# A change to a kernel

A Trainium2 kernel in raw Bass. Each change is traced through the code before it is run; then its result is given, and at the end why.

## The inputs

From the reference program:

~~~python
kernel_name = 'mk_adj_resnorm_d2_adj_r2_572398'
_drawn_inputs = setup_inputs
def setup_inputs(seed: int=0):
    np.random.seed(seed)
    _w = jnp.asarray
    def _rec_inputs():
        import jax
        import jax.numpy as jnp
        _gk = jax.random.key(seed)
        x = -0.0002928 + 1 * jax.random.normal(jax.random.fold_in(_gk, 1), (4096, 256), jnp.float32)
        _a = jax.random.bernoulli(jax.random.fold_in(_gk, 2), 0.000488281, (4096, 4096))
        _a = jnp.logical_or(_a, jnp.eye(4096, dtype=bool))
        _af = _a.astype(jnp.float32)
        _af = _af * jax.random.uniform(jax.random.fold_in(_gk, 3), (4096, 4096), jnp.float32, 0.05, 1)
        adj = _af
        return (x, adj)
    x, adj = _rec_inputs()
    def _L0_gnn_setup():
        import jax, jax.numpy as jnp
        import numpy as np
        N = 4096
        IN_F = 256
        OUT_F = 256
        key = jax.random.key(seed)
        k1, k2, k3, k4 = jax.random.split(key, 4)
        input = jax.random.normal(k1, (N, IN_F), dtype=jnp.float32)
        adj = jax.random.uniform(k2, (N, N), dtype=jnp.float32)
        W = jax.random.normal(k3, (OUT_F, IN_F), dtype=jnp.float32) / np.sqrt(IN_F)
        b = jax.random.normal(k4, (OUT_F,), dtype=jnp.float32) * 0.01
        return {'input': input, 'adj': adj, 'W': W, 'b': b}
    _L0_gnn_all = _L0_gnn_setup()
    _L0_gnn_in = {k: v for k, v in _L0_gnn_all.items() if k in ('W', 'b')}
    del _L0_gnn_all
    def _L1_gnn_setup():
        import jax, jax.numpy as jnp
        import numpy as np
        EPS = 1e-08
        key = jax.random.key(seed)
        k1, k2, k3, k4 = jax.random.split(key, 4)
        N, IN, OUT = (4096, 256, 256)
        x = jax.random.normal(k1, (N, IN), dtype=jnp.float32)
        adj = jax.random.uniform(k2, (N, N), dtype=jnp.float32)
        W = jax.random.normal(k3, (OUT, IN), dtype=jnp.float32) * (1.0 / np.sqrt(IN))
        b = jax.random.normal(k4, (OUT,), dtype=jnp.float32) * 0.01
        return {'x': x, 'adj': adj, 'W': W, 'b': b}
    _L1_gnn_all = _L1_gnn_setup()
    _L1_gnn_in = {k: v for k, v in _L1_gnn_all.items() if k in ('W', 'b')}
    del _L1_gnn_all
    return {'x': x, 'adj': adj, 'L0_gnn_W': _L0_gnn_in['W'], 'L0_gnn_b': _L0_gnn_in['b'], 'L1_gnn_W': _L1_gnn_in['W'], 'L1_gnn_b': _L1_gnn_in['b']}
def setup_inputs(seed=0):
    import zlib
    import numpy as np
    out = dict(_drawn_inputs(seed))
    spreads = {}
    factors = {'L0_gnn_b': 6.01, 'L1_gnn_b': 8.0}
    for name, (base, spread) in spreads.items():
        noise = np.random.default_rng([zlib.crc32(name.encode()), seed]).standard_normal(out[name].shape)
        drawn = base * np.exp(spread * noise) if base else spread * noise
        out[name] = jnp.asarray(drawn.astype(out[name].dtype))
    for name, factor in factors.items():
        out[name] = (out[name] * factor).astype(out[name].dtype)
    return out
~~~

## The kernel

This version passes the check below. Parts that the changes do not touch are left out, as marked.

~~~python
from contextlib import ExitStack
import concourse.bass as bass
from concourse import mybir
F32 = mybir.dt.float32
F32R = mybir.dt.float32r
ALU = mybir.AluOpType
ACT = mybir.ActivationFunctionType
P = 128
N = 4096
F = 256
LAYERS = 2
FH = F // P
WIDE = 512
ROWS = N // WIDE
IB = WIDE // P
JB = 4
CH = N // P // JB
RAW = 4
SPLIT = 2
LN_EPS = 1e-5
DEG_EPS = 1e-8
EARLY = 3
WARM = 9
SQUARE = 32
PART = WIDE // 2
QUADS = P // SQUARE
assert SPLIT <= EARLY < RAW and CH % RAW == 0 and CH % SPLIT == 0 and IB == JB
def same(g, n):
    return isinstance(g, int) and g == n
def graph_layers(nc, x, adj_t, w_t, biases, deg_turned, out):
    out_v = out.rearrange("(r b p) f -> r p b f", p=P, b=IB)
    with ExitStack() as ctx:
        def sb(name, shape, dt=F32):
            return ctx.enter_context(nc.sbuf_tensor(name, shape, dt))
        def psum(name, shape):
            return ctx.enter_context(nc.psum_tensor(name, shape, F32))
        def sem(name):
            return ctx.enter_context(nc.semaphore(name))
# ... lines 39 to 44 left out
        deg_acc = sb("deg_acc", [P, JB * WIDE])
# ... lines 46 to 48 left out
        w_hi = sb("w_hi", [P, LAYERS, FH * F], F32R)
        w_lo = sb("w_lo", [P, LAYERS, FH * F], F32R)
        bias = sb("bias", [P, LAYERS, F])
        summed = sb("summed", [P, IB, F])
        done = sb("done", [P, IB, F])
        w_raw = done[:, :, :].rearrange("p (l h) o -> p l (h o)", l=LAYERS)
        deg_quad = sb("deg_quad", [P, QUADS, IB])
        deg_four = sb("deg_four", [P, QUADS, IB])
        deg = sb("deg", [P, IB])
        eps = sb("eps", [P, 2])
        stats = sb("stats", [P, IB, 6])
        mean_var = sb("mean_var", [P, IB, 2])
        root = sb("root", [P, 2, IB])
        rstd = sb("rstd", [P, IB])
        shift = sb("shift", [P, IB])
        dis = sb("dis", [P, N // P])
        gathered = psum("gathered", [P, 2, FH * WIDE])
        lin = psum("lin", [P, IB, F])
        raw_loaded = [sem(f"raw_loaded{s}") for s in range(RAW)]
# ... lines 68 to 70 left out
        w_loaded = sem("w_loaded")
# ... lines 72 to 74 left out
        lo_ready = sem("lo_ready")
# ... lines 76 to 84 left out
        w_hi_ready = sem("w_hi_ready")
        w_lo_ready = sem("w_lo_ready")
        constants_ready = sem("constants_ready")
        deg_added = sem("deg_added")
        deg_folded = sem("deg_folded")
        deg_part_ready = sem("deg_part_ready")
        deg_quad_ready = sem("deg_quad_ready")
        deg_stored = sem("deg_stored")
        deg_returned = sem("deg_returned")
        deg_ready = sem("deg_ready")
        gath_hi_ready = sem("gath_hi_ready")
        gath_lo_ready = sem("gath_lo_ready")
# ... lines 97 to 115 left out
        block_done = sem("block_done")
        last_done = sem("last_done")
        last_lin = [lin[:, 0, :], lin[:, 2, :], gathered[:, 0, 0:F], gathered[:, 0, WIDE:WIDE + F]]
        parts = [(0, 0), (0, 1), (1, 0), (1, 1)]
        def part(i, h):
            return slice(h * WIDE + i * PART, h * WIDE + (i + 1) * PART)
        def half(t, s, h, n):
            return t[:, s, h * n:(h + 1) * n]
        def piece_ready(engine, of_pieces, of_chunks, q):
            if q % JB < JB - 1:
                engine.wait_ge(of_pieces, q - q // JB + 1)
            else:
                engine.wait_ge(of_chunks, q // JB + 1)
        with nc.Block() as block:
            @block.sync
            def _(sp):
                def load_chunk(g, row, k):
                    sp.dma_start(raw[:, k % RAW, :].rearrange("p (j i) -> p j i", j=JB),
                                 adj_t[row, k]).then_inc(raw_loaded[k % RAW], 16)
                def return_degrees(g):
                    sp.wait_ge(deg_quad_ready, g + 1)
                    sp.dma_start(deg_turned, deg_quad[:, :, :]).then_inc(deg_stored, 16)
                    sp.wait_ge(deg_stored, 16 * (g + 1))
                    for m in range(QUADS):
                        sp.dma_start(deg_four[m * SQUARE:(m + 1) * SQUARE, :, :],
                                     deg_turned[:, m, :].rearrange("(q r) b -> r q b", q=QUADS)
                                     ).then_inc(deg_returned, 16)
                def load_row_layer0(g):
                    for k in range(CH):
                        before = k - RAW
                        if before >= 1:
                            sp.wait_ge(deg_added, (CH - 1) * g + before)
                        elif before == 0:
                            sp.wait_ge(deg_added, (CH - 1) * g + 1)
                        else:
                            sp.wait_ge(deg_added, (CH - 1) * (g - 1) + before + CH)
                        load_chunk(g, g, k)
                        if k == RAW - 1:
                            return_degrees(g - 1)
                def load_row_layer1(g, store):
                    for k in range(CH):
                        sp.wait_ge(lo_ready, CH * g + k - RAW + 1)
                        load_chunk(g, g - ROWS, k)
                        if store and k == 1:
                            store_row(g - 2)
                def store_row(g):
                    sp.wait_ge(rows_done, g + 1)
                    sp.dma_start(out_v[g - ROWS], done[:, :, :]).then_inc(out_stored, 16)
                def load_piece(q):
                    k, j = divmod(q, JB)
                    sp.dma_start(half(raw, k, j, WIDE), adj_t[0, k, :, j, :]).then_inc(piece_loaded[q], 16)
                load_piece(0)
                sp.dma_start(rows[:, 1, :], x[:, 1, :]).then_inc(x_first_loaded[1], 16)
                load_piece(1)
                sp.dma_start(rows[:, 2:JB, :], x[:, 2:JB, :]).then_inc(x_loaded[0], 16)
                load_piece(2)
                load_piece(3)
                for k in range(1, CH):
                    blocks = slice(k * JB, (k + 1) * JB)
                    sp.dma_start(rows[:, blocks, :], x[:, blocks, :]).then_inc(x_loaded[k], 16)
                    if k < EARLY:
                        for q in range(k * JB, (k + 1) * JB):
                            load_piece(q)
                        continue
                    if k >= RAW:
                        sp.wait_ge(deg_added, max(k - RAW, 1))
                    load_chunk(0, 0, k)
                    if k == 5:
                        sp.dma_start(w_raw, w_t.rearrange("l p h o -> p l (h o)")).then_inc(w_loaded, 16)
                        sp.dma_start(bias[:, :, :], biases.partition_broadcast(P)).then_inc(bias_loaded, 16)
                with sp.Fori(1, ROWS) as g:
                    load_row_layer0(g)
                for k in range(CH):
                    if k < RAW:
                        sp.wait_ge(deg_added, (CH - 1) * (ROWS - 1) + k - RAW + CH)
                    else:
                        sp.wait_ge(lo_ready, CH * ROWS + k - RAW + 1)
                    load_chunk(ROWS, 0, k)
                    if k == RAW - 1:
                        return_degrees(ROWS - 1)
                load_row_layer1(ROWS + 1, store=False)
                with sp.Fori(ROWS + 2, 2 * ROWS) as g:
                    load_row_layer1(g, store=True)
                store_row(2 * ROWS - 2)
                for b in range(2):
                    sp.wait_ge(block_done, b + 1)
                    sp.dma_start(out_v[ROWS - 1, :, b, :], done[:, b, :]).then_inc(out_stored, 16)
                sp.wait_ge(last_done, 1)
                sp.dma_start(out_v[ROWS - 1, :, 3, :], done[:, 3, :]).then_inc(out_stored, 16)
                sp.wait_ge(out_stored, 16 * (ROWS - 1 + IB))
            @block.scalar
            def _(act):
                def split_chunk(g, k):
                    act.wait_ge(raw_loaded[k % RAW], 16 * (CH // RAW * g + k // RAW + (k % RAW >= EARLY)))
                    if not (isinstance(g, int) and CH * g + k < SPLIT):
                        act.wait_ge(hi_used, CH * g + k - SPLIT + 1)
                        act.wait_ge(lo_ready, CH * g + k - SPLIT + 1)
                    nc.scalar.copy(adj_hi[:, k % SPLIT, :], raw[:, k % RAW, :]).then_inc(hi_ready, 1)
                def split_gathered(g):
                    act.wait_ge(chunk_used, CH * (g + 1))
                    if not same(g, 0):
                        act.wait_ge(lin_ready, IB * g)
                    nc.scalar.copy(gath_hi[:, :], gathered[:, g % 2, :]).then_inc(gath_hi_ready, 1)
                def normalise(g, row, layer):
                    act.wait_ge(shift_ready, g + 1)
                    if layer == 1 and not same(g, ROWS):
                        act.wait_ge(out_stored, 16 * (g - ROWS))
                    for b in range(IB):
                        into = rows[:, row * IB + b, :] if layer == 0 else done[:, b, :]
                        last = nc.scalar.activation(into, summed[:, b, :], ACT.Identity,
                                                    bias=shift[:, b:b + 1], scale=rstd[:, b:b + 1])
                    last.then_inc(rows_done, 1)
                def roots(g, layer):
                    act.wait_ge(row_moments, IB * (g + 1))
                    if layer == 0:
                        nc.scalar.activation(root[:, 1, :], deg[:, :], ACT.Sqrt, bias=eps[:, 1:2])
                    nc.scalar.activation(root[:, 0, :], mean_var[:, :, 1], ACT.Sqrt,
                                         bias=eps[:, 0:1]).then_inc(root_ready, 1)
                def row(g, layer, first=False):
                    at_roots, at_normalise = (7, 7) if first else (5, 6)
                    for k in range(CH):
                        if k == 1:
                            split_gathered(g - 1)
                        split_chunk(g, k)
                        if k == at_roots:
                            roots(g - 1, layer)
                        if k == at_normalise:
                            normalise(g - 1, g - 1 - layer * ROWS, layer)
                def split_w(layer):
                    nc.scalar.copy(w_hi[:, layer, :], w_raw[:, layer, :]).then_inc(w_hi_ready, 1)
                act.dma_start(rows[:, 0, :], x[:, 0, :]).then_inc(x_first_loaded[0], 16)
                for q in range(EARLY * JB):
                    k, j = divmod(q, JB)
                    if q > 0:
                        if q < 2:
                            act.wait_ge(x_first_loaded[q], 16)
                        else:
                            act.wait_ge(x_loaded[k], 16)
                        feat = nc.scalar.copy(feat_hi[:, q, :], rows[:, q, :])
                    act.wait_ge(piece_loaded[q], 16)
                    if k >= SPLIT and j == 0:
                        act.wait_ge(hi_used, k - SPLIT + 1)
                        act.wait_ge(lo_ready, k - SPLIT + 1)
                    adjacency = nc.scalar.copy(half(adj_hi, k % SPLIT, j, WIDE), half(raw, k, j, WIDE))
                    if j < JB - 1:
# ... lines 261 to 264 left out
                for k in range(EARLY, CH):
                    act.wait_ge(x_loaded[k], 16)
                    blocks = slice(k * JB, (k + 1) * JB)
                    nc.scalar.copy(feat_hi[:, blocks, :], rows[:, blocks, :]).then_inc(feat_hi_ready, 1)
                    split_chunk(0, k)
                    if k == 6:
                        act.wait_ge(w_loaded, 16)
                        split_w(0)
                act.wait_ge(constants_ready, 1)
                row(1, 0, first=True)
                with act.Fori(2, ROWS) as g:
                    row(g, 0)
                for k in range(CH):
                    if k == 1:
                        split_gathered(ROWS - 1)
                    if k == 7:
                        normalise(ROWS - 1, ROWS - 1, 0)
                    act.wait_ge(rows_done, k + 1)
                    act.wait_ge(chunk_used, CH * (ROWS - 1) + k + 1)
                    for j in range(k * JB, (k + 1) * JB):
                        last = nc.scalar.activation(feat_hi[:, j, :], rows[:, j, :], ACT.Copy,
                                                    scale=dis[:, j:j + 1])
                    last.then_inc(feat_hi_ready, 1)
                    split_chunk(ROWS, k)
                    if k == 2:
                        split_w(1)
                    if k == 6:
                        roots(ROWS - 1, 0)
                row(ROWS + 1, 1)
                with act.Fori(ROWS + 2, 2 * ROWS) as g:
                    row(g, 1)
                g = 2 * ROWS - 1
                act.wait_ge(lin_ready, IB * g)
                def split_part(q):
                    act.wait_ge(part_summed, q + 1)
                    nc.scalar.copy(gath_hi[:, part(*parts[q])],
                                   gathered[:, g % 2, part(*parts[q])]).then_inc(part_hi_ready, 1)
                def end_root_of(b):
                    act.wait_ge(end_moments, b + 1)
                    nc.scalar.activation(root[:, 0, b:b + 1], mean_var[:, b, 1:2], ACT.Sqrt,
                                         bias=eps[:, 0:1]).then_inc(end_root, 1)
                def end_normalise(b):
                    act.wait_ge(end_shift, b + 1)
                    nc.scalar.activation(done[:, b, :], summed[:, b, :], ACT.Identity,
                                         bias=shift[:, b:b + 1], scale=rstd[:, b:b + 1]).then_inc(block_done, 1)
                split_part(0)
                split_part(1)
                split_part(2)
                act.wait_ge(out_stored, 16 * (ROWS - 1))
                end_root_of(0)
                split_part(3)
# ... lines 316 to 320 left out
                end_normalise(2)
                act.wait_ge(block_done, 3)
                act.dma_start(out_v[ROWS - 1, :, 2, :], done[:, 2, :]).then_inc(out_stored, 16)
            @block.vector
            def _(dve):
                def split_chunk(g, k):
                    dve.wait_ge(hi_ready, CH * g + k + 1)
                    if not (isinstance(g, int) and CH * g + k < SPLIT):
                        dve.wait_ge(chunk_used, CH * g + k - SPLIT + 1)
                    nc.vector.tensor_tensor(adj_lo[:, k % SPLIT, :], raw[:, k % RAW, :],
                                            adj_hi[:, k % SPLIT, :].bitcast(F32),
                                            ALU.subtract).then_inc(lo_ready, 1)
                def add_degrees(g, k):
                    if k == 1:
                        if not same(g, 0):
                            dve.wait_ge(deg_part_ready, g)
                        nc.vector.tensor_tensor(deg_acc[:, :], raw[:, 0, :], raw[:, 1, :],
                                                ALU.add).then_inc(deg_added, 1)
                    elif k > 1:
                        dve.wait_ge(deg_added, (CH - 1) * g + k - 1)
                        nc.vector.tensor_tensor(deg_acc[:, :], deg_acc[:, :], raw[:, k % RAW, :],
                                                ALU.add).then_inc(deg_added, 1)
                def fold_degrees(g):
                    dve.wait_ge(deg_added, (CH - 1) * (g + 1))
                    nc.vector.tensor_tensor(deg_acc[:, 0:2 * WIDE], deg_acc[:, 0:2 * WIDE],
                                            deg_acc[:, 2 * WIDE:4 * WIDE], ALU.add).then_inc(deg_folded, 1)
                    dve.wait_ge(deg_folded, g + 1)
                    if not same(g, 0):
                        dve.wait_ge(deg_quad_ready, g)
                    nc.vector.tensor_tensor(deg_part[:, :], deg_acc[:, 0:WIDE],
                                            deg_acc[:, WIDE:2 * WIDE], ALU.add).then_inc(deg_part_ready, 1)
                def turn_degrees(g):
                    dve.wait_ge(deg_part_ready, g + 1)
                    if not same(g, 0):
                        dve.wait_ge(deg_ready, g)
                    nc.vector.tensor_reduce(deg_quad[:, :, :].rearrange("p m b -> p b m"),
                                            deg_part[:, :].rearrange("p (b m s) -> p b m s", b=IB, m=QUADS),
                                            mybir.AxisListType.X, ALU.add,
                                            apply_transpose=True).then_inc(deg_quad_ready, 1)
                def sum_degrees(g):
                    dve.wait_ge(deg_returned, 16 * QUADS * (g + 1))
                    if not same(g, 0):
                        dve.wait_ge(root_ready, g)
                    nc.vector.tensor_reduce(deg[:, :], deg_four[:, :, :].rearrange("p q b -> p b q"),
                                            mybir.AxisListType.X, ALU.add).then_inc(deg_ready, 1)
                def split_gathered(g):
                    dve.wait_ge(gath_hi_ready, g + 1)
                    nc.vector.tensor_tensor(gath_lo[:, :], gathered[:, g % 2, :], gath_hi[:, :].bitcast(F32),
                                            ALU.subtract).then_inc(gath_lo_ready, 1)
                def sum_rows(g, row, layer, blocks):
                    if blocks[0] == 0 and not same(g, 0):
                        dve.wait_ge(rows_done, g)
                    if blocks[0] == 0 and layer == 0:
                        dve.wait_ge(deg_ready, g + 1)
                    for b in blocks:
                        dve.wait_ge(lin_ready, IB * g + b + 2 - b % 2)
                        if layer == 0:
                            nc.vector.scalar_tensor_tensor(
                                summed[:, b, :], bias[:, 0, :], deg[:, b:b + 1], lin[:, b, :],
                                ALU.mult, ALU.add).then_inc(lin_read, 1)
                        else:
                            nc.vector.scalar_tensor_tensor(
                                summed[:, b, :], lin[:, b, :], dis[:, bass.ds(row * IB + b, 1)],
                                rows[:, row * IB + b, :], ALU.mult, ALU.add).then_inc(lin_read, 1)
                    for b in blocks:
                        dve.wait_ge(lin_read, IB * g + b + 1)
                        other = rows[:, row * IB + b, :] if layer == 0 else bias[:, 1, :]
                        nc.vector.tensor_tensor(summed[:, b, :], summed[:, b, :], other,
                                                ALU.add).then_inc(row_summed, 1)
                    for b in blocks:
                        dve.wait_ge(row_summed, IB * g + b + 1)
                        nc.vector.bn_stats(stats[:, b, :], summed[:, b, :]).then_inc(row_stats, 1)
                def stats_written(g):
                    dve.wait_ge(row_stats, IB * (g + 1))
                def moments(g):
                    for b in range(IB):
                        nc.vector.bn_aggr(mean_var[:, b, :], stats[:, b, :]).then_inc(row_moments, 1)
                def scales(g, row, layer):
                    dve.wait_ge(root_ready, g + 1)
                    if layer == 0:
                        nc.vector.reciprocal(dis[:, bass.ds(row * IB, IB)], root[:, 1, :])
                    nc.vector.reciprocal(rstd[:, :], root[:, 0, :]).then_inc(rstd_ready, 1)
                    dve.wait_ge(rstd_ready, g + 1)
                    nc.vector.scalar_tensor_tensor(shift[:, :], mean_var[:, :, 0], -1.0, rstd[:, :],
                                                   ALU.mult, ALU.mult).then_inc(shift_ready, 1)
                def row(g, layer, features=False, first=False):
                    degrees = layer == 0
                    behind = features or first
                    sums, at_moments, at_scales = (2, 3), 4, 5
                    if first:
                        sums, at_moments, at_scales = (3, 5), 6, 7
                    elif features:
                        sums, at_moments, at_scales = (3, 4), 5, 6
                    for k in range(CH):
                        if features:
                            split_features(k)
                        if k == at_moments:
                            stats_written(g - 1)
                        split_chunk(g, k)
                        if k == 0 and degrees and not behind:
                            add_degrees(g - 1, CH - 1)
                            fold_degrees(g - 1)
                            turn_degrees(g - 1)
                        if k == 0:
                            split_gathered(g - 1)
                        if k == 0 and first:
                            add_degrees(g - 1, CH - 2)
                        if k == 1 and behind:
                            add_degrees(g - 1, CH - 1)
                            fold_degrees(g - 1)
                            turn_degrees(g - 1)
                        if k == at_scales:
                            scales(g - 1, g - 1 - layer * ROWS, layer)
                        if k > 0 and degrees and not features:
                            add_degrees(g, k - 1)
                        if k == sums[0]:
                            if degrees:
                                sum_degrees(g - 1)
                            sum_rows(g - 1, g - 1 - layer * ROWS, layer, range(0, IB // 2))
                        if k == sums[1]:
                            sum_rows(g - 1, g - 1 - layer * ROWS, layer, range(IB // 2, IB))
                        if k == at_moments:
                            moments(g - 1)
                def split_features(k):
                    dve.wait_ge(feat_hi_ready, CH + k + 1)
                    for j in range(k * JB, (k + 1) * JB):
                        last = nc.vector.scalar_tensor_tensor(
                            feat_lo[:, j, :], rows[:, j, :], dis[:, j:j + 1], feat_hi[:, j, :].bitcast(F32),
                            ALU.mult, ALU.subtract)
                    last.then_inc(feat_lo_ready, 1)
                nc.vector.memset(gath_lo[:, 0:WIDE].bitcast(F32), 1.0).then_inc(warm_ready, 1)
                nc.vector.memset(eps[:, 0:1], LN_EPS)
                nc.vector.memset(eps[:, 1:2], DEG_EPS).then_inc(constants_ready, 1)
# ... lines 454 to 456 left out
                for q in range(EARLY * JB):
# ... lines 458 to 466 left out
                    adjacency = nc.vector.tensor_tensor(half(adj_lo, k % SPLIT, j, WIDE), half(raw, k, j, WIDE),
                                                        half(adj_hi, k % SPLIT, j, WIDE).bitcast(F32), ALU.subtract)
                    feat.then_inc(piece_feat_lo_ready if j < JB - 1 else feat_lo_ready, 1)
                    adjacency.then_inc(piece_lo_ready if j < JB - 1 else lo_ready, 1)
                def split_w(layer):
                    dve.wait_ge(w_hi_ready, layer + 1)
                    nc.vector.tensor_tensor(w_lo[:, layer, :], w_raw[:, layer, :], w_hi[:, layer, :].bitcast(F32),
                                            ALU.subtract).then_inc(w_lo_ready, 1)
                def split_x(k):
                    blocks = slice(k * JB, (k + 1) * JB)
                    dve.wait_ge(feat_hi_ready, k + 1)
                    nc.vector.tensor_tensor(feat_lo[:, blocks, :], rows[:, blocks, :],
                                            feat_hi[:, blocks, :].bitcast(F32),
                                            ALU.subtract).then_inc(feat_lo_ready, 1)
                added_with = {3: 2, 5: 3, 6: 4}
                add_degrees(0, 1)
                split_x(EARLY)
                for k in range(EARLY, CH):
                    split_chunk(0, k)
                    if k in added_with:
                        add_degrees(0, added_with[k])
                    if k < CH - 1:
                        split_x(k + 1)
                add_degrees(0, CH - 3)
                split_w(0)
                dve.wait_ge(bias_loaded, 16)
                row(1, 0, first=True)
                with dve.Fori(2, ROWS) as g:
                    row(g, 0)
                row(ROWS, 0, features=True)
                split_w(1)
                row(ROWS + 1, 1)
# ... lines 499 to 505 left out
                def split_part(q):
                    dve.wait_ge(part_hi_ready, q + 1)
                    nc.vector.tensor_tensor(gath_lo[:, part(*parts[q])], gathered[:, g % 2, part(*parts[q])],
                                            gath_hi[:, part(*parts[q])].bitcast(F32),
                                            ALU.subtract).then_inc(part_lo_ready, 1)
                def end_sum(b):
                    dve.wait_ge(lin_ready, IB * g + b + 1)
                    nc.vector.scalar_tensor_tensor(
                        summed[:, b, :], last_lin[b], dis[:, N // P - IB + b:N // P - IB + b + 1],
                        rows[:, N // P - IB + b, :], ALU.mult, ALU.add).then_inc(end_summed, 1)
                def end_stats_of(b):
                    dve.wait_ge(end_summed, b + 1)
                    nc.vector.bn_stats(stats[:, b, :], summed[:, b, :]).then_inc(end_stats, 1)
                def end_moments_of(b):
                    dve.wait_ge(end_stats, b + 1)
                    nc.vector.bn_aggr(mean_var[:, b, :], stats[:, b, :]).then_inc(end_moments, 1)
                def end_rstd_of(b):
                    dve.wait_ge(end_root, b + 1)
                    nc.vector.reciprocal(rstd[:, b:b + 1], root[:, 0, b:b + 1]).then_inc(end_rstd, 1)
                def end_shift_of(b):
                    dve.wait_ge(end_rstd, b + 1)
                    nc.vector.scalar_tensor_tensor(shift[:, b:b + 1], mean_var[:, b, 0:1], -1.0,
                                                   rstd[:, b:b + 1], ALU.mult, ALU.mult).then_inc(end_shift, 1)
# ... lines 529 to 554 left out
                dve.wait_ge(end_shift, 4)
                nc.vector.tensor_scalar(done[:, 3, :], summed[:, 3, :], rstd[:, 3:4], shift[:, 3:4],
                                        ALU.mult, ALU.add).then_inc(last_done, 1)
            @block.tensor
            def _(pe):
                def product(parity, h, k, j, feat, adjacency, start=False, stop=False):
                    return nc.tensor.matmul(half(gathered, parity, h, WIDE), half(feat, k * JB + j, h, P),
                                            half(adjacency, k % SPLIT, j, WIDE), start=start, stop=stop)
                def chunk(g, parity, k):
                    pe.wait_ge(hi_ready, CH * g + k + 1)
# ... lines 565 to 574 left out
                    last.then_inc(hi_used, 1)
                    pe.wait_ge(lo_ready, CH * g + k + 1)
                    for j in range(JB):
                        for h in range(FH):
                            last = product(parity, h, k, j, feat_hi, adj_lo, stop=(k == CH - 1 and j == JB - 1))
                    last.then_inc(chunk_used, 1)
                def linear_half(b, h, layer, into):
                    columns = slice(h * WIDE + b * P, h * WIDE + (b + 1) * P)
                    for gath, w in ((gath_hi, w_hi), (gath_hi, w_lo), (gath_lo, w_hi)):
                        last = nc.tensor.matmul(into, gath[:, columns], half(w, layer, h, F),
                                                start=(h == 0 and gath is gath_hi and w is w_hi),
                                                stop=(h == FH - 1 and gath is gath_lo))
                    return last
                def linear(g, layer, into):
                    for b in range(IB):
                        for h in range(FH):
                            last = linear_half(b, h, layer, into[b])
                        last.then_inc(lin_ready, 1)
                def finish(g, layer):
                    if same(g, 0):
                        pe.wait_ge(w_lo_ready, 1)
                    else:
                        pe.wait_ge(lin_read, IB * g)
                    pe.wait_ge(gath_hi_ready, g + 1)
                    pe.wait_ge(gath_lo_ready, g + 1)
                    linear(g, layer, [lin[:, b, :] for b in range(IB)])
                def row(g, parity, layer):
                    chunk(g, parity, 0)
                    finish(g - 1, layer)
                    for k in range(1, CH):
                        chunk(g, parity, k)
# ... lines 606 to 638 left out
                pe.wait_ge(hi_ready, CH * (g + 1))
                pe.wait_ge(lo_ready, CH * (g + 1))
                def product_part(q):
                    i, h = parts[q]
                    slot = (CH - 1) % SPLIT
                    for j in range(JB):
                        columns = slice(j * WIDE + i * PART, j * WIDE + (i + 1) * PART)
                        for feat, adjacency in ((feat_lo, adj_hi), (feat_hi, adj_hi), (feat_hi, adj_lo)):
                            last = nc.tensor.matmul(gathered[:, 1, part(i, h)],
                                                    half(feat, (CH - 1) * JB + j, h, P),
                                                    adjacency[:, slot, columns], start=False,
                                                    stop=(j == JB - 1 and adjacency is adj_lo),
                                                    skip_group_check=(i == 1))
                    last.then_inc(part_summed, 1)
# ... lines 653 to 669 left out
def kernel(x, adj, L0_gnn_W, L0_gnn_b, L1_gnn_W, L1_gnn_b):
    import numpy as np
    import concourse.bacc as bacc
    from concourse.bass_utils import run_bass_kernel_spmd
    adj_t = np.ascontiguousarray(
        np.asarray(adj).reshape(ROWS, WIDE, CH, JB, P).transpose(0, 2, 4, 3, 1))
    w_t = np.ascontiguousarray(np.stack(
        [np.asarray(w).T.reshape(FH, P, F).transpose(1, 0, 2) for w in (L0_gnn_W, L1_gnn_W)]))
    arrays = {
        "x": np.ascontiguousarray(np.asarray(x).reshape(N // P, P, F).transpose(1, 0, 2)), "adj_t": adj_t, "w_t": w_t,
        "biases": np.stack([np.asarray(L0_gnn_b), np.asarray(L1_gnn_b)]),
    }
    nc = bacc.Bacc("TRN2", target_bir_lowering=False, num_devices=1)
    args = [nc.dram_tensor(n, a.shape, mybir.dt.from_np(a.dtype), kind="ExternalInput").ap()
            for n, a in arrays.items()]
    deg_turned = nc.dram_tensor("deg_turned", (P, QUADS, IB), F32, kind="Internal").ap()
    out = nc.dram_tensor("out", (N, F), F32, kind="ExternalOutput").ap()
# ... lines 687 to 690 left out
~~~

## The check

Each version is built for the chip and then run in the instruction-level simulator with its race detector on. The run must end, and the outputs must be finite and agree with the reference within bounds. A version can fail by a data race, a semaphore race, a deadlock, NaN or inf, wrong values, a read of memory that it has not written, or a refusal by the build. The simulator fills memory that was never written with NaN and refuses most reads of bytes that still belong to an earlier tile. The race detector takes semaphore waits and drains, with what follows from them, as order. Queue order serves between TensorE's matmuls and transposes, except in the row-tile case below; on another engine it does not order a compute instruction's write after an earlier compute instruction's read, whatever the distance. It also counts as data races, when nothing orders them, two engines on one PSUM bank and 32-partition quadrant, reads included; two matmuls from different row tiles of one tiling mode into one bank and quadrant; and two Pool instructions in which different Q7 cores both read or both write the same 16 partitions, the cores being counted from each operand's start partition. A wait on an engine's compute instruction covers its earlier compute instructions. Most reads of SBUF or PSUM bytes last written under another tensor's name are refused, padding included.

## Change 1, to the kernel above

~~~diff
--- before.py
+++ after.py
@@ -20,14 +20,17 @@
 LN_EPS = 1e-5
 DEG_EPS = 1e-8
 EARLY = 3
+GATE = 4
 WARM = 9
 SQUARE = 32
 PART = WIDE // 2
 QUADS = P // SQUARE
+STRIP = N // QUADS
+STRIPS = IB * QUADS
 assert SPLIT <= EARLY < RAW and CH % RAW == 0 and CH % SPLIT == 0 and IB == JB
 def same(g, n):
     return isinstance(g, int) and g == n
-def graph_layers(nc, x, adj_t, w_t, biases, deg_turned, out):
+def graph_layers(nc, x, adj_t, adj_first, w_t, biases, deg_turned, out):
     out_v = out.rearrange("(r b p) f -> r p b f", p=P, b=IB)
     with ExitStack() as ctx:
         def sb(name, shape, dt=F32):
@@ -54,6 +57,8 @@
         w_raw = done[:, :, :].rearrange("p (l h) o -> p l (h o)", l=LAYERS)
         deg_quad = sb("deg_quad", [P, QUADS, IB])
         deg_four = sb("deg_four", [P, QUADS, IB])
+        deg_cols = sb("deg_cols", [P, QUADS, IB])
+        strip_raw = sb("strip_raw", [P, 2, STRIP])
         deg = sb("deg", [P, IB])
         eps = sb("eps", [P, 2])
         stats = sb("stats", [P, IB, 6])
@@ -85,6 +90,8 @@
         w_hi_ready = sem("w_hi_ready")
         w_lo_ready = sem("w_lo_ready")
         constants_ready = sem("constants_ready")
+        strip_loaded = [sem(f"strip_loaded{d}") for d in range(STRIPS)]
+        strip_summed = sem("strip_summed")
         deg_added = sem("deg_added")
         deg_folded = sem("deg_folded")
         deg_part_ready = sem("deg_part_ready")
@@ -119,6 +126,10 @@
         parts = [(0, 0), (0, 1), (1, 0), (1, 1)]
         def part(i, h):
             return slice(h * WIDE + i * PART, h * WIDE + (i + 1) * PART)
+        strip_at = [0, 1, 2, 3, 4] + [(d - 5) % 3 for d in range(5, STRIPS)]
+        def strip(d):
+            return (strip_raw[:, 0, :], strip_raw[:, 1, :], summed[:, :, :].rearrange("p b f -> p (b f)"),
+                    deg_acc[:, 0:STRIP], deg_acc[:, STRIP:2 * STRIP])[strip_at[d]]
         def half(t, s, h, n):
             return t[:, s, h * n:(h + 1) * n]
         def piece_ready(engine, of_pieces, of_chunks, q):
@@ -133,24 +144,23 @@
                     sp.dma_start(raw[:, k % RAW, :].rearrange("p (j i) -> p j i", j=JB),
                                  adj_t[row, k]).then_inc(raw_loaded[k % RAW], 16)
                 def return_degrees(g):
-                    sp.wait_ge(deg_quad_ready, g + 1)
+                    sp.wait_ge(deg_quad_ready, g)
                     sp.dma_start(deg_turned, deg_quad[:, :, :]).then_inc(deg_stored, 16)
-                    sp.wait_ge(deg_stored, 16 * (g + 1))
+                    sp.wait_ge(deg_stored, 16 * g)
                     for m in range(QUADS):
                         sp.dma_start(deg_four[m * SQUARE:(m + 1) * SQUARE, :, :],
                                      deg_turned[:, m, :].rearrange("(q r) b -> r q b", q=QUADS)
                                      ).then_inc(deg_returned, 16)
                 def load_row_layer0(g):
                     for k in range(CH):
-                        before = k - RAW
-                        if before >= 1:
-                            sp.wait_ge(deg_added, (CH - 1) * g + before)
-                        elif before == 0:
-                            sp.wait_ge(deg_added, (CH - 1) * g + 1)
+                        if k >= RAW:
+                            sp.wait_ge(deg_added, (CH - 1) * (g - 1) + max(k - RAW, 1))
+                        elif same(g, 1):
+                            sp.wait_ge(lo_ready, CH + k - RAW + 1)
                         else:
-                            sp.wait_ge(deg_added, (CH - 1) * (g - 1) + before + CH)
+                            sp.wait_ge(deg_added, (CH - 1) * (g - 2) + k - RAW + CH)
                         load_chunk(g, g, k)
-                        if k == RAW - 1:
+                        if k == RAW - 1 and not same(g, 1):
                             return_degrees(g - 1)
                 def load_row_layer1(g, store):
                     for k in range(CH):
@@ -178,16 +188,17 @@
                             load_piece(q)
                         continue
                     if k >= RAW:
-                        sp.wait_ge(deg_added, max(k - RAW, 1))
+                        sp.wait_ge(lo_ready, k - RAW + 1)
                     load_chunk(0, 0, k)
-                    if k == 5:
+                    if k == CH - 1:
                         sp.dma_start(w_raw, w_t.rearrange("l p h o -> p l (h o)")).then_inc(w_loaded, 16)
                         sp.dma_start(bias[:, :, :], biases.partition_broadcast(P)).then_inc(bias_loaded, 16)
-                with sp.Fori(1, ROWS) as g:
+                load_row_layer0(1)
+                with sp.Fori(2, ROWS) as g:
                     load_row_layer0(g)
                 for k in range(CH):
                     if k < RAW:
-                        sp.wait_ge(deg_added, (CH - 1) * (ROWS - 1) + k - RAW + CH)
+                        sp.wait_ge(deg_added, (CH - 1) * (ROWS - 2) + k - RAW + CH)
                     else:
                         sp.wait_ge(lo_ready, CH * ROWS + k - RAW + 1)
                     load_chunk(ROWS, 0, k)
@@ -231,12 +242,20 @@
                         nc.scalar.activation(root[:, 1, :], deg[:, :], ACT.Sqrt, bias=eps[:, 1:2])
                     nc.scalar.activation(root[:, 0, :], mean_var[:, :, 1], ACT.Sqrt,
                                          bias=eps[:, 0:1]).then_inc(root_ready, 1)
+                def sum_strips(strips):
+                    for d in strips:
+                        act.wait_ge(strip_loaded[d], 16)
+                        nc.scalar.activation(strip(d), strip(d), ACT.Copy,
+                                             accum_out=deg_cols[:, d % QUADS, d // QUADS:d // QUADS + 1]
+                                             ).then_inc(strip_summed, 1)
                 def row(g, layer, first=False):
                     at_roots, at_normalise = (7, 7) if first else (5, 6)
                     for k in range(CH):
                         if k == 1:
                             split_gathered(g - 1)
                         split_chunk(g, k)
+                        if first and k < 5:
+                            sum_strips(range(6 + 2 * k, 8 + 2 * k))
                         if k == at_roots:
                             roots(g - 1, layer)
                         if k == at_normalise:
@@ -267,9 +286,13 @@
                     blocks = slice(k * JB, (k + 1) * JB)
                     nc.scalar.copy(feat_hi[:, blocks, :], rows[:, blocks, :]).then_inc(feat_hi_ready, 1)
                     split_chunk(0, k)
+                    if k == 5:
+                        sum_strips([0])
                     if k == 6:
-                        act.wait_ge(w_loaded, 16)
-                        split_w(0)
+                        sum_strips([1, 2])
+                act.wait_ge(w_loaded, 16)
+                split_w(0)
+                sum_strips([3, 4, 5])
                 act.wait_ge(constants_ready, 1)
                 row(1, 0, first=True)
                 with act.Fori(2, ROWS) as g:
@@ -277,8 +300,6 @@
                 for k in range(CH):
                     if k == 1:
                         split_gathered(ROWS - 1)
-                    if k == 7:
-                        normalise(ROWS - 1, ROWS - 1, 0)
                     act.wait_ge(rows_done, k + 1)
                     act.wait_ge(chunk_used, CH * (ROWS - 1) + k + 1)
                     for j in range(k * JB, (k + 1) * JB):
@@ -288,8 +309,10 @@
                     split_chunk(ROWS, k)
                     if k == 2:
                         split_w(1)
+                    if k == 5:
+                        roots(ROWS - 1, 0)
                     if k == 6:
-                        roots(ROWS - 1, 0)
+                        normalise(ROWS - 1, ROWS - 1, 0)
                 row(ROWS + 1, 1)
                 with act.Fori(ROWS + 2, 2 * ROWS) as g:
                     row(g, 1)
@@ -332,36 +355,40 @@
                                             ALU.subtract).then_inc(lo_ready, 1)
                 def add_degrees(g, k):
                     if k == 1:
-                        if not same(g, 0):
-                            dve.wait_ge(deg_part_ready, g)
+                        if same(g, 1):
+                            dve.wait_ge(strip_summed, 5)
+                        else:
+                            dve.wait_ge(deg_part_ready, g - 1)
                         nc.vector.tensor_tensor(deg_acc[:, :], raw[:, 0, :], raw[:, 1, :],
                                                 ALU.add).then_inc(deg_added, 1)
                     elif k > 1:
-                        dve.wait_ge(deg_added, (CH - 1) * g + k - 1)
+                        dve.wait_ge(deg_added, (CH - 1) * (g - 1) + k - 1)
                         nc.vector.tensor_tensor(deg_acc[:, :], deg_acc[:, :], raw[:, k % RAW, :],
                                                 ALU.add).then_inc(deg_added, 1)
                 def fold_degrees(g):
-                    dve.wait_ge(deg_added, (CH - 1) * (g + 1))
+                    dve.wait_ge(deg_added, (CH - 1) * g)
                     nc.vector.tensor_tensor(deg_acc[:, 0:2 * WIDE], deg_acc[:, 0:2 * WIDE],
                                             deg_acc[:, 2 * WIDE:4 * WIDE], ALU.add).then_inc(deg_folded, 1)
-                    dve.wait_ge(deg_folded, g + 1)
-                    if not same(g, 0):
-                        dve.wait_ge(deg_quad_ready, g)
+                    dve.wait_ge(deg_folded, g)
+                    if not same(g, 1):
+                        dve.wait_ge(deg_quad_ready, g - 1)
                     nc.vector.tensor_tensor(deg_part[:, :], deg_acc[:, 0:WIDE],
                                             deg_acc[:, WIDE:2 * WIDE], ALU.add).then_inc(deg_part_ready, 1)
                 def turn_degrees(g):
-                    dve.wait_ge(deg_part_ready, g + 1)
-                    if not same(g, 0):
-                        dve.wait_ge(deg_ready, g)
+                    dve.wait_ge(deg_part_ready, g)
+                    dve.wait_ge(deg_ready, g)
                     nc.vector.tensor_reduce(deg_quad[:, :, :].rearrange("p m b -> p b m"),
                                             deg_part[:, :].rearrange("p (b m s) -> p b m s", b=IB, m=QUADS),
                                             mybir.AxisListType.X, ALU.add,
                                             apply_transpose=True).then_inc(deg_quad_ready, 1)
                 def sum_degrees(g):
-                    dve.wait_ge(deg_returned, 16 * QUADS * (g + 1))
-                    if not same(g, 0):
+                    parts = deg_cols if same(g, 0) else deg_four
+                    if same(g, 0):
+                        dve.wait_ge(strip_summed, STRIPS)
+                    else:
+                        dve.wait_ge(deg_returned, 16 * QUADS * g)
                         dve.wait_ge(root_ready, g)
-                    nc.vector.tensor_reduce(deg[:, :], deg_four[:, :, :].rearrange("p q b -> p b q"),
+                    nc.vector.tensor_reduce(deg[:, :], parts[:, :, :].rearrange("p q b -> p b q"),
                                             mybir.AxisListType.X, ALU.add).then_inc(deg_ready, 1)
                 def split_gathered(g):
                     dve.wait_ge(gath_hi_ready, g + 1)
@@ -404,43 +431,38 @@
                     nc.vector.scalar_tensor_tensor(shift[:, :], mean_var[:, :, 0], -1.0, rstd[:, :],
                                                    ALU.mult, ALU.mult).then_inc(shift_ready, 1)
                 def row(g, layer, features=False, first=False):
-                    degrees = layer == 0
-                    behind = features or first
-                    sums, at_moments, at_scales = (2, 3), 4, 5
-                    if first:
-                        sums, at_moments, at_scales = (3, 5), 6, 7
-                    elif features:
-                        sums, at_moments, at_scales = (3, 4), 5, 6
+                    degrees = layer == 0 and not first
+                    sums, at_moments, at_scales = ((5, 6), 7, 7) if first else ((2, 3), 4, 5)
                     for k in range(CH):
                         if features:
                             split_features(k)
                         if k == at_moments:
                             stats_written(g - 1)
                         split_chunk(g, k)
-                        if k == 0 and degrees and not behind:
+                        if k == 0 and degrees and not features:
                             add_degrees(g - 1, CH - 1)
                             fold_degrees(g - 1)
                             turn_degrees(g - 1)
                         if k == 0:
                             split_gathered(g - 1)
-                        if k == 0 and first:
-                            add_degrees(g - 1, CH - 2)
-                        if k == 1 and behind:
+                        if k == 0 and features:
                             add_degrees(g - 1, CH - 1)
                             fold_degrees(g - 1)
                             turn_degrees(g - 1)
-                        if k == at_scales:
-                            scales(g - 1, g - 1 - layer * ROWS, layer)
-                        if k > 0 and degrees and not features:
+                        if first and k == at_moments:
+                            moments(g - 1)
+                        if k > 0 and layer == 0 and not features:
                             add_degrees(g, k - 1)
                         if k == sums[0]:
-                            if degrees:
+                            if layer == 0:
                                 sum_degrees(g - 1)
                             sum_rows(g - 1, g - 1 - layer * ROWS, layer, range(0, IB // 2))
                         if k == sums[1]:
                             sum_rows(g - 1, g - 1 - layer * ROWS, layer, range(IB // 2, IB))
-                        if k == at_moments:
+                        if k == at_moments and not first:
                             moments(g - 1)
+                        if k == at_scales:
+                            scales(g - 1, g - 1 - layer * ROWS, layer)
                 def split_features(k):
                     dve.wait_ge(feat_hi_ready, CH + k + 1)
                     for j in range(k * JB, (k + 1) * JB):
@@ -478,16 +500,11 @@
                     nc.vector.tensor_tensor(feat_lo[:, blocks, :], rows[:, blocks, :],
                                             feat_hi[:, blocks, :].bitcast(F32),
                                             ALU.subtract).then_inc(feat_lo_ready, 1)
-                added_with = {3: 2, 5: 3, 6: 4}
-                add_degrees(0, 1)
                 split_x(EARLY)
                 for k in range(EARLY, CH):
                     split_chunk(0, k)
-                    if k in added_with:
-                        add_degrees(0, added_with[k])
                     if k < CH - 1:
                         split_x(k + 1)
-                add_degrees(0, CH - 3)
                 split_w(0)
                 dve.wait_ge(bias_loaded, 16)
                 row(1, 0, first=True)
@@ -555,6 +572,14 @@
                 dve.wait_ge(end_shift, 4)
                 nc.vector.tensor_scalar(done[:, 3, :], summed[:, 3, :], rstd[:, 3:4], shift[:, 3:4],
                                         ALU.mult, ALU.add).then_inc(last_done, 1)
+            @block.gpsimd
+            def _(pool):
+                pool.wait_ge(raw_loaded[GATE % RAW], 16 * (GATE // RAW + (GATE % RAW >= EARLY)))
+                for d in range(STRIPS):
+                    users = [e for e in range(d) if strip_at[e] == strip_at[d]]
+                    if users:
+                        pool.wait_ge(strip_summed, users[-1] + 1)
+                    pool.dma_start(strip(d), adj_first[d]).then_inc(strip_loaded[d], 16)
             @block.tensor
             def _(pe):
                 def product(parity, h, k, j, feat, adjacency, start=False, stop=False):
@@ -673,10 +698,12 @@
     from concourse.bass_utils import run_bass_kernel_spmd
     adj_t = np.ascontiguousarray(
         np.asarray(adj).reshape(ROWS, WIDE, CH, JB, P).transpose(0, 2, 4, 3, 1))
+    adj_first = np.ascontiguousarray(
+        np.asarray(adj)[:WIDE].reshape(IB, P, QUADS, STRIP).transpose(0, 2, 1, 3)).reshape(STRIPS, P, STRIP)
     w_t = np.ascontiguousarray(np.stack(
         [np.asarray(w).T.reshape(FH, P, F).transpose(1, 0, 2) for w in (L0_gnn_W, L1_gnn_W)]))
     arrays = {
-        "x": np.ascontiguousarray(np.asarray(x).reshape(N // P, P, F).transpose(1, 0, 2)), "adj_t": adj_t, "w_t": w_t,
+        "x": np.ascontiguousarray(np.asarray(x).reshape(N // P, P, F).transpose(1, 0, 2)), "adj_t": adj_t, "adj_first": adj_first, "w_t": w_t,
         "biases": np.stack([np.asarray(L0_gnn_b), np.asarray(L1_gnn_b)]),
     }
     nc = bacc.Bacc("TRN2", target_bir_lowering=False, num_devices=1)
~~~

### Trace

1. Hunks in order.
 - Constants GATE=4, STRIP=1024, STRIPS=16; a new argument `adj_first`.
 - New tensors `deg_cols` [P,4,4] and `strip_raw` [P,2,1024]; 16 semaphores `strip_loaded`, and `strip_summed`.
 - `strip_at`/`strip(d)` map strips onto `strip_raw`, `summed` and the two halves of `deg_acc`.
 - SP: `return_degrees` counts from row 1; raw slot waits are renumbered; row 0 is gated by `lo_ready`; the `w_raw` load moves to k=7; row 1 is peeled from the loop.
 - ACT: `sum_strips`; later `split_w(0)`; roots/normalise of row 7 move to k=5/6 of row 8.
 - DVE: degree counts are shifted by one row; `sum_degrees(0)` reads `deg_cols`; the `row` schedule changes; row 0 adds are removed.
 - Pool: 16 strip DMAs. Host: `adj_first`.

2. Space. The declarations of lines 39 to 44 and 46 to 48 are left out, but uses give shapes: raw 32 KiB, adj_hi and adj_lo 16 each, feat_hi, feat_lo and rows 32 each, gath_hi and gath_lo 4 each, deg_part 2. Printed: deg_acc 8, w_hi and w_lo 4 each, bias 2, summed 4, done 4. That is 196 KiB = 200704 bytes. Small tensors including `deg_cols` are about 536, and `strip_raw` adds 8192: about 209432. The Trainium skill's SBUF page gives about 208 KiB usable after the descriptor scratch, 212992. About 3.5 KiB remains on these inferred shapes.

3. Are the strip values right? `adj_first` has order (b, q, p, c), so d = 4b+q holds rows b*128+p and columns q*1024 onward. `accum_out=deg_cols[:, d % QUADS, d // QUADS:...]` lands at [p,q,b]. `sum_degrees(0)` reduces "p q b -> p b q" over q, giving deg[p,b], a full row sum, the same quantity the older path forms. All 16 columns are written for d=0..15, and `strip_summed >= 16` precedes the read. ACT's accumulator output is, by the ScalarE tables page, the sum along the free dimension; the page does not spell out the reset between instructions, but an output named per instruction for one strip is its plain use.

4. Strip slots. `strip_at` is 0,1,2,3,4,0,1,2,0,1,2,0,1,2,0,1. Pool waits: d=5 needs `strip_summed` 1, d=6 needs 2, d=7 needs 3, d=8 needs 6 (user 5), d=15 needs 13 (user 12). ACT sums in order: 0 at k=5, 1 and 2 at k=6, 3 to 5 after the loop, then pairs 6,7 up to 14,15 in row 1 at k=0..4. Every reload therefore follows the activation that read and rewrote that slot in place. Each DMA has its own semaphore, so no counts mix.

5. Can borrowed memory collide with its owner? `deg_acc` is first written by `add_degrees(1,1)`, which has `dve.wait_ge(strip_summed, 5)`; strips 3 and 4 are its only users. `summed` is used by strips 2, 7, 10 and 13; `sum_rows(0)` writes it only after `sum_degrees(0)` has waited for 16 on the same queue. Views are of the same tensors, so no foreign name appears.

6. Gate: `raw_loaded[0] >= 16*(1+0)` is the load of chunk (0,4), as chunk 0 came through pieces. The next increment of that semaphore, chunk (1,0), needs `lo_ready` 5, after chunk (0,4) was used. No ambiguity.

7. Raw slots. Row 0: k=4 waits `lo_ready` 1, k=7 waits 4; the removed adds leave ACT's copy and DVE's subtraction as readers, and the latter waited for `hi_ready`. Row 1: k=0 waits `8+0-4+1` = 5, chunk (0,4); k=3 waits 8. For k=4 and 5, `deg_added` 1 covers `add(1,1)` over slots 0 and 1; k=6 needs 2, k=7 needs 3. Row 2: k=0 needs 4, which is `add(1,4)`; k=3 needs 7, `add(1,7)`, issued in DVE's row 2 at k=0. Row 8: k=3 needs 42+7=49, `add(7,7)` in the feature row at k=0. `add(1,k)` reads chunks whose `hi_ready` DVE already awaited in `split_chunk`.

8. Does the peeled row 1 deadlock? DVE at k=2 needs five strips, done by ACT before its row 1. At k=5 it needs 16, which ACT reaches after `split_chunk(1,4)`; that needs `lo_ready` 11, DVE's chunk (1,2), and chunk (1,4) loaded on `deg_added` 1. DVE provides both at k=2. PE's `finish(0)` needs `gath_hi_ready` and `gath_lo_ready` 1; ACT provides the first at k=1, DVE the second at k=0 once that arrives. No cycle through ACT's strips 6 and 7, since past its gate Pool waits only for `strip_summed`.

9. End of row 1: DVE at k=7 awaits stats, splits, does `moments(0)`, `add(1,6)`, then `scales(0)` waits `root_ready` 1. ACT's `roots(0)` follows `split_chunk(1,7)`, which needs `lo_ready` 14, chunk (1,5). It needs `row_moments` 4, already issued by DVE before the wait. `normalise(0)` follows. `moments` is emitted once on either branch.

10. Degree round trip. Row 2: `add(1,7)`, fold with `deg_added` 7 and `deg_folded` 1, turn with `deg_part_ready` 1 and `deg_ready` 1. SP: `deg_quad_ready` 1, `deg_stored` 16, four returns; `sum_degrees(1)` at k=2 needs 64 and `root_ready` 1. Last: return(7) needs 7 and 112, the sum needs 448; rows 1 to 7 make seven trips. `deg_quad`, `deg_turned` and `deg_four` reuse are all behind `deg_ready` g, which follows the full earlier return. `add(g,1)` waits `deg_part_ready` g-1 before overwriting `deg_acc`. In `fold`, trip g=2 waits for `deg_quad_ready` 0, harmless. Overwriting `deg` waits for `root_ready` g, after ACT's read and, through `row_moments`, DVE's.

11. Feature row. DVE sums at k=2,3, moments at 4, scales at 5. ACT roots at k=5 after `split_chunk(8,5)`, needing `lo_ready` for (8,3). DVE k=5 needs ACT's features 5 and chunk 5, both before roots. Normalise at k=6 gives `rows_done` 8, which ACT itself awaits only at k=7. `dis` for row 7 precedes `shift_ready`, so its read at k=7 is ordered. Earlier scheduling in this row therefore closes.

12. `w_raw`: SP issues it after chunk (0,7); ACT then waits `w_loaded`, DVE `w_hi_ready`, PE `w_lo_ready`. ACT's strips 3 to 5 come after `split_w(0)`, so nothing loops. `bias_loaded` is still awaited before row 1.

13. Left out: the `graph_layers` call and part of PE's `chunk`; the argument order follows the `arrays` dictionary with `adj_first` third, matching the signature. Pool DMAs are same-dtype [128,1024] to SBUF, which is legal.

14. No fault was met. The riskiest new access is the borrowing of `summed` and `deg_acc` as strip buffers; `dve.wait_ge(strip_summed, STRIPS)` and `dve.wait_ge(strip_summed, 5)` close it. Residual risk is space and the accumulator's build rules. The forecast is a pass.

Verdict before the run: it passes the check (chance of passing: 84 in 100).

### Result

The version passed the check. It also gave the right result on a Trainium2 chip.

## Why change 1 passed

A near version deadlocked:

~~~text
DeadlockException: Deadlock detected!
simulate(): machine quiescent with 9 timeline(s) still parked — deadlock:
  The program has branches, so an instruction said to be still to come may never run.
  Core 0: ACT is stuck at I-387 (Activation, kernel.py:248): strip_loaded0 (Sem143) is 0 and must be >= 16. Nothing found on this core adds to it.
  Core 0: PL is stuck at I-3668 (EventSemaphore): barrier_Pool_Activation_PE_DVE_SP_gather (Sem96) is 0 and must be >= 4. SP I-3665 (Drain, just after kernel.py:215) would add 1, but comes 96 instructions after I-89, where SP is stuck; 3 more instructions would add to it.
[cut]
~~~

From that version to this one:

~~~diff
--- before.py
+++ after.py
@@ -124,11 +124,11 @@
         last_done = sem("last_done")
         last_lin = [lin[:, 0, :], lin[:, 2, :], gathered[:, 0, 0:F], gathered[:, 0, WIDE:WIDE + F]]
+        parts = [(0, 0), (0, 1), (1, 0), (1, 1)]
+        def part(i, h):
+            return slice(h * WIDE + i * PART, h * WIDE + (i + 1) * PART)
         strip_at = [0, 1, 2, 3, 4] + [(d - 5) % 3 for d in range(5, STRIPS)]
         def strip(d):
             return (strip_raw[:, 0, :], strip_raw[:, 1, :], summed[:, :, :].rearrange("p b f -> p (b f)"),
                     deg_acc[:, 0:STRIP], deg_acc[:, STRIP:2 * STRIP])[strip_at[d]]
-        parts = [(0, 0), (0, 1), (1, 0), (1, 1)]
-        def part(i, h):
-            return slice(h * WIDE + i * PART, h * WIDE + (i + 1) * PART)
         def half(t, s, h, n):
             return t[:, s, h * n:(h + 1) * n]
@@ -573,4 +573,12 @@
                 nc.vector.tensor_scalar(done[:, 3, :], summed[:, 3, :], rstd[:, 3:4], shift[:, 3:4],
                                         ALU.mult, ALU.add).then_inc(last_done, 1)
+            @block.gpsimd
+            def _(pool):
+                pool.wait_ge(raw_loaded[GATE % RAW], 16 * (GATE // RAW + (GATE % RAW >= EARLY)))
+                for d in range(STRIPS):
+                    users = [e for e in range(d) if strip_at[e] == strip_at[d]]
+                    if users:
+                        pool.wait_ge(strip_summed, users[-1] + 1)
+                    pool.dma_start(strip(d), adj_first[d]).then_inc(strip_loaded[d], 16)
             @block.tensor
             def _(pe):
~~~

The place most easily broken is the new hand-over of row 0's degrees. ACT waits at `act.wait_ge(strip_loaded[d], 16)` before each sum, and DVE waits for `strip_summed` 5 before its first write to `deg_acc`, which strips 3 and 4 borrow, and for `STRIPS` before `sum_degrees(0)`. ACT's own sums raise `strip_summed`, so both waits rest on `strip_loaded`, and only one line raises that: `pool.dma_start(strip(d), adj_first[d]).then_inc(strip_loaded[d], 16)`.

The near version has the ACT and DVE waits but no Pool block. Its message says so: ACT is stuck on `strip_loaded0`, which "is 0 and must be >= 16. Nothing found on this core adds to it." Pool is already parked at the closing barrier, which fits an engine with no body; the other parked timelines likely wait downstream of ACT. The deciding rule, from the code and the message, is that a wait needs an increment somewhere.

With the block present the chain has no cycle. Pool's gate needs 16 on `raw_loaded[0]`, first raised by chunk (0,4), and ACT's first strip comes only after `split_chunk(0, 5)`. Reloads wait only on earlier sums: strip 5 needs 1, strip 8 needs 6, strip 15 needs 13. ACT makes six sums before row 1, so DVE's wait for 5 is met; the last pair follows `split_chunk(1, 4)`, which needs `lo_ready` 11, given at DVE's k=2, before DVE's wait for 16 at k=5.

The trace in hindsight. Steps 4, 6 and 8 decided it: they recount the slot waits (1, 2, 3, 6, 13), the gate of 16, and the path to 16 sums through `lo_ready` 11, and so show that every wait on the strip semaphores has a producer that runs in time. Step 2's total of 209432 bytes rests partly on shapes inferred from uses, because some declarations are left out; the build settles that the space suffices. Step 3 leaned on plain use of the accumulator output without a stated reset; the passing check and the right result on the chip settle that for these inputs. Step 13 assumed the argument order of the unprinted call, which the right result also supports.

To carry over. When a change makes engines wait on new DMA semaphores, find the line on the issuing engine that raises each one, then walk that engine's own waits (here the gate and the slot-reuse counts) to see that none depends on a consumer still blocked.
